# A change to a kernel

A Trainium2 kernel in raw Bass. Each change is traced through the code before it is run; then its result is given, and at the end why.

## The reference

~~~python
import numpy as np
import jax
import jax.numpy as jnp
def _softmax(x, axis=-1):
    return jax.nn.softmax(x, axis=axis)
def _gelu(x):
    return jax.nn.gelu(x, approximate=True)
def _silu(x):
    return jax.nn.silu(x)
def _sigmoid(x):
    return jax.nn.sigmoid(x)
def _layernorm(x, axis=-1, eps=1e-05):
    m = jnp.mean(x, axis=axis, keepdims=True)
    v = jnp.var(x, axis=axis, keepdims=True)
    return (x - m) / jnp.sqrt(v + eps)
def _scatter_add(tgt, idx, src, axis=0):
    return tgt.at[idx].add(src)
def _segment_sum(src, seg, n):
    return jax.ops.segment_sum(src, seg, n)
kernel_name = 'mk_adaln_d1_jaxref_r4_b2f533'
def setup_inputs(seed: int=0):
    np.random.seed(seed)
    _w = jnp.asarray
    def _L0_attn_setup():
        import jax, jax.numpy as jnp
        import numpy as np
        D_MODEL = 256
        NUM_HEADS = 16
        D_K = D_MODEL // NUM_HEADS
        THETA = 10000.0
        NEG_INF = -1000000000.0
        def _rope(x, positions):
            half = D_K // 2
            inv_freq = 1.0 / THETA ** (jnp.arange(0, D_K, 2, dtype=jnp.float32) / D_K)
            angles = positions.astype(jnp.float32)[:, None] * inv_freq
            cos, sin = (jnp.cos(angles), jnp.sin(angles))
            xe = x[..., 0::2]
            xo = x[..., 1::2]
            re = xe * cos - xo * sin
            ro = xe * sin + xo * cos
            return jnp.stack([re, ro], axis=-1).reshape(x.shape).astype(x.dtype)
        key = jax.random.key(seed)
        ks = jax.random.split(key, 5)
        sigma = np.sqrt(2.0 / (D_MODEL + D_MODEL))
        x = jax.random.normal(ks[0], (2, 512, D_MODEL), dtype=jnp.float32)
        mk = lambda k: (sigma * jax.random.normal(k, (D_MODEL, D_MODEL))).astype(jnp.float32)
        return {'x': x, 'Wq': mk(ks[1]), 'bq': jnp.zeros((D_MODEL,), jnp.float32), 'Wk': mk(ks[2]), 'bk': jnp.zeros((D_MODEL,), jnp.float32), 'Wv': mk(ks[3]), 'bv': jnp.zeros((D_MODEL,), jnp.float32), 'Wo': mk(ks[4]), 'bo': jnp.zeros((D_MODEL,), jnp.float32), 'token_positions': jnp.arange(512, dtype=jnp.int64) if jax.config.jax_enable_x64 else jnp.arange(512, dtype=jnp.int32)}
    _L0_attn_in = _L0_attn_setup()
    def _L0_ffn_setup():
        import jax, jax.numpy as jnp
        import numpy as np
        B, S, D = (4, 512, 256)
        E, F = (8, 1024)
        key = jax.random.key(seed)
        ks = jax.random.split(key, 5)
        x = jax.random.normal(ks[0], (B, S, D), dtype=jnp.float32)
        switch_w = jax.random.normal(ks[1], (D, E), dtype=jnp.float32) * D ** (-0.5)
        switch_b = jnp.zeros((E,), dtype=jnp.float32)
        w1 = jax.random.normal(ks[2], (E, D, F), dtype=jnp.float32) * D ** (-0.5)
        b1 = jnp.zeros((E, F), dtype=jnp.float32)
        w2 = jax.random.normal(ks[3], (E, F, D), dtype=jnp.float32) * F ** (-0.5)
        b2 = jnp.zeros((E, D), dtype=jnp.float32)
        return {'x': x, 'switch_w': switch_w, 'switch_b': switch_b, 'w1': w1, 'b1': b1, 'w2': w2, 'b2': b2}
    _L0_ffn_in = _L0_ffn_setup()
    _L0_c = _w((lambda *s: np.random.randn(*s).astype(np.float32) * 0.05)(8, 256))
    _L0_wmod = _w((lambda *s: np.random.randn(*s).astype(np.float32) * 0.05)(256, 6 * 256) * 256 ** (-0.5))
    _d = {'L0_attn_x': _L0_attn_in['x'], 'L0_attn_Wq': _L0_attn_in['Wq'], 'L0_attn_bq': _L0_attn_in['bq'], 'L0_attn_Wk': _L0_attn_in['Wk'], 'L0_attn_bk': _L0_attn_in['bk'], 'L0_attn_Wv': _L0_attn_in['Wv'], 'L0_attn_bv': _L0_attn_in['bv'], 'L0_attn_Wo': _L0_attn_in['Wo'], 'L0_attn_bo': _L0_attn_in['bo'], 'L0_attn_token_positions': _L0_attn_in['token_positions'], 'L0_ffn_switch_w': _L0_ffn_in['switch_w'], 'L0_ffn_switch_b': _L0_ffn_in['switch_b'], 'L0_ffn_w1': _L0_ffn_in['w1'], 'L0_ffn_b1': _L0_ffn_in['b1'], 'L0_ffn_w2': _L0_ffn_in['w2'], 'L0_ffn_b2': _L0_ffn_in['b2'], 'L0_c': _L0_c, 'L0_wmod': _L0_wmod}
    _x0 = _d['L0_attn_x']
    _d['L0_attn_x'] = jax.random.normal(jax.random.fold_in(jax.random.key(seed), 1), (8, 512, 256), dtype=_x0.dtype)
    del _x0
    return _d
def reference(L0_attn_x, L0_attn_Wq, L0_attn_bq, L0_attn_Wk, L0_attn_bk, L0_attn_Wv, L0_attn_bv, L0_attn_Wo, L0_attn_bo, L0_attn_token_positions, L0_ffn_switch_w, L0_ffn_switch_b, L0_ffn_w1, L0_ffn_b1, L0_ffn_w2, L0_ffn_b2, L0_c, L0_wmod):
    def _L0_attn_ref(x, Wq, bq, Wk, bk, Wv, bv, Wo, bo, token_positions):
        import jax, jax.numpy as jnp
        import numpy as np
        D_MODEL = 256
        NUM_HEADS = 16
        D_K = D_MODEL // NUM_HEADS
        THETA = 10000.0
        NEG_INF = -1000000000.0
        def _rope(x, positions):
            half = D_K // 2
            inv_freq = 1.0 / THETA ** (jnp.arange(0, D_K, 2, dtype=jnp.float32) / D_K)
            angles = positions.astype(jnp.float32)[:, None] * inv_freq
            cos, sin = (jnp.cos(angles), jnp.sin(angles))
            xe = x[..., 0::2]
            xo = x[..., 1::2]
            re = xe * cos - xo * sin
            ro = xe * sin + xo * cos
            return jnp.stack([re, ro], axis=-1).reshape(x.shape).astype(x.dtype)
        B, S, D = x.shape
        Q = x @ Wq.T + bq
        K = x @ Wk.T + bk
        V = x @ Wv.T + bv
        def split_heads(t):
            return t.reshape(B, S, NUM_HEADS, D_K).transpose(0, 2, 1, 3)
        Q, K, V = (split_heads(Q), split_heads(K), split_heads(V))
        pos = jnp.arange(S)
        Q = _rope(Q, pos)
        K = _rope(K, pos)
        scale = 1.0 / jnp.sqrt(jnp.float32(D_K))
        scores = jnp.einsum('bhqd,bhkd->bhqk', Q, K) * scale
        causal = jnp.tril(jnp.ones((S, S), dtype=bool))
        scores = jnp.where(causal, scores, NEG_INF)
        weights = jax.nn.softmax(scores, axis=-1)
        attn = jnp.einsum('bhqk,bhkd->bhqd', weights, V)
        concat = attn.transpose(0, 2, 1, 3).reshape(B, S, D)
        return concat @ Wo.T + bo
    def _L0_ffn_ref(x, switch_w, switch_b, w1, b1, w2, b2):
        import jax, jax.numpy as jnp
        import numpy as np
        B, S, D = (4, 512, 256)
        E, F = (8, 1024)
        b, s, d = x.shape
        t = x.reshape(-1, d)
        logits = t @ switch_w + switch_b
        route_prob = jax.nn.softmax(logits, axis=-1)
        route_prob_max = jnp.max(route_prob, axis=-1)
        routes = jnp.argmax(route_prob, axis=-1)
        out = jnp.zeros_like(t)
        n_experts = w1.shape[0]
        for e in range(n_experts):
            h = jax.nn.gelu(t @ w1[e] + b1[e])
            y = h @ w2[e] + b2[e]
            mask = (routes == e)[:, None]
            out = jnp.where(mask, y, out)
        out = out * route_prob_max[:, None]
        return out.reshape(b, s, d)
    x = L0_attn_x
    mod = (_silu(L0_c) @ L0_wmod).reshape(L0_c.shape[0], 6, 1, -1)
    sa, ca, ga, sb, cb, gb = (mod[:, 0], mod[:, 1], mod[:, 2], mod[:, 3], mod[:, 4], mod[:, 5])
    ga = (2 * (ga >= 0) - 1) * jnp.maximum(jnp.abs(ga), 0.25)
    gb = (2 * (gb >= 0) - 1) * jnp.maximum(jnp.abs(gb), 0.25)
    h = _layernorm(x, axis=-1) * (1 + ca) + sa
    x = x + ga * _L0_attn_ref(h, L0_attn_Wq, L0_attn_bq, L0_attn_Wk, L0_attn_bk, L0_attn_Wv, L0_attn_bv, L0_attn_Wo, L0_attn_bo, L0_attn_token_positions)
    h = _layernorm(x, axis=-1) * (1 + cb) + sb
    x = x + gb * _L0_ffn_ref(h, L0_ffn_switch_w, L0_ffn_switch_b, L0_ffn_w1, L0_ffn_b1, L0_ffn_w2, L0_ffn_b2)
    return x
_drawn_inputs = setup_inputs
def setup_inputs(seed=0):
    import zlib
    import numpy as np
    out = dict(_drawn_inputs(seed))
    spreads = {'L0_attn_bq': (0.0, 0.8),
     'L0_attn_bk': (0.0, 2.0),
     'L0_attn_bv': (0.0, 0.314),
     'L0_attn_bo': (0.0, 0.313),
     'L0_ffn_switch_b': (0.0, 0.426),
     'L0_ffn_b1': (0.0, 0.8),
     'L0_ffn_b2': (0.0, 0.8)}
    factors = {}
    for name, (base, spread) in spreads.items():
        noise = np.random.default_rng([zlib.crc32(name.encode()), seed]).standard_normal(out[name].shape)
        drawn = base * np.exp(spread * noise) if base else spread * noise
        out[name] = jnp.asarray(drawn.astype(out[name].dtype))
    for name, factor in factors.items():
        out[name] = (out[name] * factor).astype(out[name].dtype)
    return out
~~~

## The kernel

This version passes the check below. Parts that the changes do not touch are left out, as marked.

~~~python
import concourse.bass as bass
from concourse import mybir
from contextlib import ExitStack, nullcontext
from math import prod
F32 = mybir.dt.float32
F16 = mybir.dt.float16
BF16 = mybir.dt.bfloat16
I32 = mybir.dt.int32
ALU = mybir.AluOpType
ACT = mybir.ActivationFunctionType
AX = mybir.AxisListType
B, S, D = 8, 512, 256
H = 16
DK = D // H
P = 128
QT = S // P
NT = B * QT
KC = D // P
E, F = 8, 1024
NSLOT_T = NT + E
# ... lines 21 to 24 left out
HW = 64
NEG = -1.0e30
ROUND = 1.5 * 2.0 ** 23
SCALE = 1.0 / DK ** 0.5
# ... lines 29 to 34 stand in the diff
        n = min(2, S // length(blk)) if length(blk) * 2 <= S else 1
        for first in range(0, 2, n):
            for j in range(2):
                out.append((blk, first, n, j))
    return out
MAX_SHOTS = shots(lambda qt: P * (qt + 1))
EXP_SHOTS = shots(lambda kb: S - P * kb)
# ... lines 42 to 44 left out
def ge(eng, sem, count):
    if isinstance(count, int) and count <= 0:
        return
    eng.wait_ge(sem, count)
def build(nc, x, wq, bq, wk, bk, wv, bv, wo, bo, switch_w, switch_b, w1, b1, w2, b2, c, wmod,
          rope_cos, rope_sin, out):
    with ExitStack() as whole:
        sems = {}
        def sem(name):
# ... lines 54 to 61 stand in the diff
        logits = sb("logits", [P, NT, E])
        mod_t = sb("mod_t", [P, 6 * KC, B])
# ... lines 64 to 96 stand in the diff
        def bank(name):
            return ctx.enter_context(nc.psum_tensor(name, [P, 512], F32))
# ... lines 99 to 121 left out
        gated = sb("gated", [P, D])
# ... lines 123 to 144 left out
        mod_m = prob[0:B, 1, 2560:2560 + 2 * D].rearrange("p (g d) -> p g d", g=2)
        BR = 4 * D // 64
# ... lines 147 to 153 stand in the diff
        w_loaded, wo_loaded, mod_loaded, c_loaded = sem("w_loaded"), sem("wo_loaded"), sem("mod_loaded"), sem("c_loaded")
        bias_loaded, rope_loaded = sem("bias_loaded"), sem("rope_loaded")
        bias_spread = sem("bias_spread")
        masks_done = sem("masks_done")
# ... lines 158 to 163 stand in the diff
        xt_ps, ht_done, qk_ps, v_ps = sem("xt_ps"), sem("ht_done"), sem("qk_ps"), sem("v_ps")
        rope_done, rot_done, hi_done, lo_done = (sem("rope_done"), sem("rot_done"), sem("hi_done"),
                                                 sem("lo_done"))
# ... lines 167 to 199 left out
        def _(sp):
# ... lines 201 to 217 left out
            sp.dma_start(gates_dram.rearrange("g (b d) -> b g d", b=B), mod_r).then_inc(gates_saved, 16)
            sp.wait_ge(gates_saved, 16)
            sp.dma_start(gate_a[:, :, :].rearrange("p b d -> p (b d)"), gates_dram[0].partition_broadcast(P)).then_inc(gates_loaded, 16)
# ... lines 221 to 223 left out
            def swap_xr(b, half, k):
                sp.wait_ge(x1_done, QT * (b - 1))
# ... lines 226 to 231 stand in the diff
                    load_xs(2 * k + half + 1, 1 - half)
                    swap_xr(2 * k + half, half, k)
# ... lines 234 to 236 left out
            for half in range(2):
                b = B - 2 + half
                sp.wait_ge(x1_done, QT * (b + 1))
# ... lines 240 to 245 stand in the diff
            nc.gpsimd.memset(ident16[:, :], 0.0).then_inc(masks_done, 1)
            nc.gpsimd.memset(ident_b[:, :], 0.0).then_inc(masks_done, 1)
            nc.gpsimd.memset(causal[:, :, :], 0.0).then_inc(masks_done, 1)
            pool.wait_ge(masks_done, 4)
            for m in (ident, ident16, ident_b):
# ... lines 251 to 267 left out
            def rotate(T, par, t):
# ... lines 269 to 271 left out
                nc.gpsimd.tensor_tensor(rot[:, :], rot_a[:, :], rot_b[:, :], ALU.add).then_inc(rot_done, 1)
# ... lines 273 to 297 left out
        def _(pe):
            mm = nc.tensor.matmul
# ... lines 300 to 349 left out
            def q_transposes(T, par, t, ps):
                pe.wait_ge(hi_done, 2 * T + 2)
# ... lines 352 to 363 left out
            def max_scores(V, par, g, s):
                qt, first, n, j = MAX_SHOTS[s]
# ... lines 366 to 372 left out
                for m in range(n):
                    mm(ps_max[j][:, m * L:(m + 1) * L], q_t[:, par, 2 * g + first + m, qt * P:(qt + 1) * P],
                       k_t[:, par, j, 2 * g + first + m, 0:L], start=(m == 0), stop=False,
                       skip_group_check=True)
                o = ps_max[j][:, 0:n * L].rearrange("p (m l) -> p m l", m=n)[:, :, L - P:L]
                mm(o, ident_b[:, :], causal[:, 0:n, :], start=False, stop=True,
                   skip_group_check=True).then_inc(max_ps, 1)
# ... lines 380 to 388 left out
            def scores(U, par, g, s):
                kb, first, n, j = EXP_SHOTS[s]
# ... lines 391 to 395 left out
                for m in range(n):
                    last = mm(ps_sc[j][:, m * L:(m + 1) * L], k_t[:, par, j, 2 * g + first + m, kb * P:(kb + 1) * P],
                              q_t[:, par, 2 * g + first + m, kb * P:S], start=(m == 0), stop=(m == n - 1),
                              skip_group_check=True)
# ... lines 400 to 507 left out
        def _(act):
# ... lines 509 to 539 left out
            def exps(U, half, s):
                kb, first, n, j = EXP_SHOTS[s]
# ... lines 542 to 587 left out
        def _(dve):
            done = [0]
            def link(ins):
                done[0] += 1
                ins.then_inc(setup_chain, 1)
                dve.wait_ge(setup_chain, done[0])
# ... lines 594 to 604 left out
            def zeros(par):
                for j in range(2):
                    rows = slice(HW * (1 - j), HW * (2 - j))
# ... lines 608 to 642 left out
            def rope(T, t, ps=ps_b):
# ... lines 644 to 648 left out
                b2 = rot_b[:, :].rearrange("p (h d two) -> p h d two", two=2, d=DK // 2)
# ... lines 650 to 664 left out
            def keep_kt(T, par, t, ps=ps_a):
                dve.wait_ge(aug_ps, 2 * T + 2)
                nc.vector.tensor_copy(k_t[HW:P, par, 1, :, t * P:(t + 1) * P],
                                      ps[HW:P, :].bitcast(F16).rearrange("p (m q) -> p m q", q=P)).then_inc(kt2_kept, 1)
            def maxima(V, half, s):
                qt, first, n, j = MAX_SHOTS[s]
# ... lines 671 to 675 left out
            def negated(V, half, par, g):
                dve.wait_ge(max_done, NSHOT * V + NSHOT)
                q_v = q_aug[:, par, :, :].rearrange("p t (h w) -> p t h w", w=HW)
                nc.vector.tensor_scalar(q_v[:, :, HG * g:HG * (g + 1), 3 * DK], row_max[:, half, :, :],
                                        -1.0, None, ALU.mult).then_inc(negmax_done, 1)
            def divide(W, par, g):
# ... lines 682 to 685 left out
                nc.vector.tensor_tensor(att[:, par, :, HG * DK * g:HG * DK * (g + 1)].rearrange("p t (c d) -> p t c d", c=HG),
                                        sums[:, :, :, 0:DK], recip[:, :, :, None].to_broadcast([P, QT, HG, DK]),
                                        ALU.mult).then_inc(att_done, 1)
            def residual(X, b, par, t, load_count):
                if t == 0:
                    dve.wait_ge(xr_loaded[par], load_count)
                dve.wait_ge(o_ps, X + 1)
                gate = gate_a[:, b, :] if isinstance(b, int) else gate_a[:, bass.ds(b, 1), :].rearrange("p b d -> p (b d)")
                nc.vector.tensor_tensor(gated[:, :], ps_nd[:, KC * P:KC * P + D], gate, ALU.mult).then_inc(gated_done, 1)
                dve.wait_ge(gated_done, X + 1)
                nc.vector.tensor_tensor(xr[:, par, t, :], xr[:, par, t, :], gated[:, :], ALU.add).then_inc(x1_done, 1)
# ... lines 697 to 731 left out
            def unit(i, n):
# ... lines 733 to 763 left out
                if has(i, n + LEAD + 1):
                    with when(dve, i, n + LEAD + 1):
# ... lines 766 to 768 left out
                        modulate(T + 1, bass.ds(b_t, 1))
                if has_t:
                    with when(dve, i, n + LEAD):
                        keep_kt(T, *place(n + LEAD))
            all_units(dve, unit)
# ... lines 774 to 781 stand in the diff
        def bank(name):
            return ctx.enter_context(nc.psum_tensor(name, [P, 512], F32))
        x1 = sb("x1", [P, 2, QT, D])
        rows = sb("rows", [P, 2, QT, 2 * D], F16)
# ... lines 786 to 798 left out
        ps_logit, ps_rank, ps_token = bank("ps_logit"), bank("ps_rank"), bank("ps_token")
# ... lines 800 to 803 left out
        iota_i = sb("iota_i", [P, NSLOT_T])
        ecmp = sb("ecmp", [P, NSLOT_T, E])
        ahead = sb("ahead", [P, P])
        ones = sb("ones", [P, P])
        small = sb("small", [P, 512])
        top, denom, prob_max, first = (small[:, n * NT:(n + 1) * NT] for n in range(4))
        tiles_of, tiles_a, tiles_b, start_of = (small[:, 128 + n * E:128 + (n + 1) * E] for n in range(4))
# ... lines 811 to 817 stand in the diff
        in_row = h_t[:, :, :, :].rearrange("p a c s -> p (a c s)").bitcast(F16)[:, 0:NT * P].rearrange("p (t r) -> p t r", r=P)
        spare = x1[:, :, :, :].rearrange("p a t d -> p (a t d)").bitcast(F16)
        in_tile = spare[:, 0:NT * NSLOT_T].rearrange("p (t j) -> p t j", j=NSLOT_T)
# ... lines 821 to 828 stand in the diff
        rows_stored = [sem("c_rows_stored0"), sem("c_rows_stored1")]
        raw_loaded, raw_scaled, w_hi_done, w_lo_done = ([sem(f"{n}{c}") for c in range(4)] for n in
                                                        ("raw_loaded", "raw_scaled", "w_hi_done", "w_lo_done"))
        half_set, gate_done, gate_saved = sem("c_half_set"), sem("c_gate_done"), sem("c_gate_saved")
        slots_found = sem("c_slots_found")
# ... lines 834 to 839 left out
        hi_done, lo_done, logit_kept = sem("c_hi_done"), sem("c_lo_done"), sem("c_logit_kept")
# ... lines 841 to 871 left out
        def _(sp):
            for b in range(2):
                sp.dma_start(x1[:, b, :, :], x1_v[b]).then_inc(x1_loaded[b], 16)
            sp.dma_start(b2_f[:, :], b2.rearrange("e (c p) -> (e c) p", p=P)).then_inc(b2_split_in, 16)
            sp.dma_start(sw[:, :, :], switch_w.rearrange("(c p) e -> p c e", p=P)).then_inc(small_in, 16)
            sp.dma_start(sw_b[:, :], switch_b.partition_broadcast(P)).then_inc(small_in, 16)
            sp.dma_start(b1_nat[:, :], b1.rearrange("e (f p) -> (e f) p", p=P)).then_inc(small_in, 16)
# ... lines 879 to 881 left out
            for n in range(3):
                sp.dma_start(b2_parts[n:n + 1, :].rearrange("a (r p) -> a r p", p=P), b2_s[:, n, :]).then_inc(b2_spread, 16)
            def next_chunk(e, c):
                sp.wait_ge(w_lo_done[c], e + 1)
# ... lines 886 to 892 stand in the diff
                    sp.wait_ge(xh, QT * (b + 1))
                    sp.dma_start(x1[:, u, :, :], x1_v[b + 2]).then_inc(x1_loaded[u], 16)
                if not isinstance(b, int) or b:
                    store_rows(b - 1, 1 - u)
                    e, half = before(i, u)
                    for c in (2 * half, 2 * half + 1):
                        next_chunk(e, c)
            batches(sp, step)
            store_rows(B - 1, 1)
# ... lines 902 to 908 stand in the diff
                    next_chunk(e, c)
            sp.wait_ge(gate_saved, 16)
            sp.wait_ge(b2_spread, 48)
            for u in range(2):
                sp.wait_ge(rows_stored[u], 16 * (B // 2))
# ... lines 914 to 922 stand in the diff
            def low_half(e, c, scaled_before):
                pool.wait_ge(raw_scaled[c], scaled_before + 1)
                nc.gpsimd.tensor_tensor(chunk(w1_lo, w2_lo, e, c), staged(c), chunk(w1_hi, w2_hi, e, c),
                                        ALU.subtract).then_inc(w_lo_done[c], 1)
            def step(i, u):
                if not (last(i) and u):
                    rstd_of(2 * i + u + 1)
                low_half(i, 2 * u + 1, i)
# ... lines 931 to 938 left out
            nc.gpsimd.memset(ahead[:, :], 1.0).then_inc(iotas, 1)
            pool.wait_ge(iotas, 9)
            nc.gpsimd.affine_select(out=ahead[:, :], in_=ahead[:, :], compare_op=ALU.is_gt, fill=0.0, base=0,
                                    pattern=[[1, P]], channel_multiplier=-1).then_inc(iotas, 1)
            rstd_of(0)
            batches(pool, step)
            with pool.Fori(E // 2, E - 1) as e:
                for c in range(W_CHUNKS):
# ... lines 947 to 955 stand in the diff
        def _(pe):
            mm = nc.tensor.matmul
            pe.wait_ge(small_in, 48)
            nc.tensor.transpose(ps_rank[:, 0:E * F // P], b1_nat[:, :], ident[0:E * F // P, 0:E * F // P]).then_inc(b1_ps, 1)
            def normed(b):
                for t in range(QT):
                    pe.wait_ge(xh, QT * b + t + 1)
                    for k in range(KC):
                        done = nc.tensor.transpose(ps_xt[k][:, t * P:(t + 1) * P], xhat[:, t, k * P:(k + 1) * P], ident[:, :])
                done.then_inc(xt_ps, 1)
            def step(i, u):
                b = 2 * i + u
                pe.wait_ge(ht_done, KC * b + KC)
                for t in range(QT):
                    for k in range(KC):
                        at = (t % 2) * D + k * P
                        done = nc.tensor.transpose(ps_row[t // 2][:, at:at + P], h_t[:, u, k, t * P:(t + 1) * P], ident[:, :])
                    if t % 2:
                        done.then_inc(row_ps, 1)
                if not (last(i) and u):
                    normed(b + 1)
                ge(pe, logit_kept, b)
                for t in range(QT):
                    for k in range(KC):
                        done = mm(ps_logit[:, t * E:(t + 1) * E], h_t[:, u, k, t * P:(t + 1) * P], sw[:, k, :],
                                  start=(t == 0 and k == 0), stop=(k == KC - 1), skip_group_check=True)
                done.then_inc(logit_ps, 1)
# ... lines 983 to 989 left out
            mm(ps_rank[:, NT * E:2 * NT * E], ones[:, :], flat, start=False, stop=True, skip_group_check=True).then_inc(rank_ps, 1)
# ... lines 991 to 996 left out
        def _(act):
            act.wait_ge(b1_ps, 1)
            nc.scalar.activation(b1_t[:, :, :].rearrange("p e f -> p (e f)"), ps_rank[:, 0:E * F // P], ACT.Copy).then_inc(b1_kept, 1)
            def high_half(e, c, scale_raw):
                act.wait_ge(raw_loaded[c], 16 * e + 16)
                nc.scalar.activation(chunk(w1_hi, w2_hi, e, c), staged(c), ACT.Copy, scale=W_SCALE).then_inc(w_hi_done[c], 1)
# ... lines 1003 to 1005 left out
            def step(i, u):
                b = 2 * i + u
                ge(act, rows_stored[u], 16 * i)
                for q in range(2):
                    act.wait_ge(row_ps, 2 * b + q + 1)
                    nc.scalar.activation(rows[:, u, 2 * q:2 * q + 2, 0:D], ps_row[q][:, :].rearrange("p (t d) -> p t d", t=2),
                                         ACT.Copy).then_inc(hi_done, 1)
                for c in (2 * u, 2 * u + 1):
                    high_half(i, c, c % 2 == 1)
                act.wait_ge(logit_ps, b + 1)
                nc.scalar.activation(logits[:, bass.ds(QT * b, QT), :].rearrange("p t e -> p (t e)"), ps_logit[:, 0:QT * E],
                                     ACT.Copy).then_inc(logit_kept, 1)
# ... lines 1018 to 1026 left out
        def _(dve):
            def statistics(b, par, load_count):
                dve.wait_ge(x1_loaded[par], load_count)
# ... lines 1030 to 1037 left out
                nc.vector.tensor_scalar(var_eps[:, :], mean_var[:, :, 1], LN_EPS, None, ALU.add).then_inc(var, 1)
            def low_rows(b, par):
                for q in range(2):
                    dve.wait_ge(hi_done, 2 * b + q + 1)
                    pair = rows[:, par, 2 * q:2 * q + 2, :]
                    nc.vector.tensor_tensor(pair[:, :, D:2 * D], ps_row[q][:, :].rearrange("p (t d) -> p t d", t=2),
                                            pair[:, :, 0:D], ALU.subtract).then_inc(lo_done, 1)
# ... lines 1045 to 1049 left out
            def step(i, u):
                b = 2 * i + u
                dve.wait_ge(rs, b + 1)
                for t in range(QT):
                    nc.vector.tensor_scalar(xhat[:, t, :], x1[:, u, t, :], mean_var[:, t, 0:1], rstd[:, t:t + 1],
                                            ALU.subtract, ALU.mult).then_inc(xh, 1)
                if not (last(i) and u):
                    statistics(b + 1, 1 - u, 16 * (i + (u + 1) // 2 + 1))
                if not isinstance(b, int) or b:
                    e, half = before(i, u)
                    low_half(e, 2 * half)
                    low_rows(b - 1, 1 - u)
                dve.wait_ge(xt_ps, b + 1)
                for k in range(KC):
                    nc.vector.tensor_scalar(h_t[:, u, k, :], ps_xt[k][:, :],
                                            mod_t[:, 4 * KC + k, bass.ds(b, 1)], mod_t[:, 3 * KC + k, bass.ds(b, 1)],
                                            ALU.mult, ALU.add).then_inc(ht_done, 1)
# ... lines 1067 to 1081 left out
            def link(ins):
                done[0] += 1
                ins.then_inc(chain, 1)
                dve.wait_ge(chain, done[0])
            tt, ts, red = nc.vector.tensor_tensor, nc.vector.tensor_scalar, nc.vector.tensor_reduce
# ... lines 1087 to 1092 left out
            tt(shifted, logits[:, :, :], top_b, ALU.subtract).then_inc(shifted_done, 1)
# ... lines 1094 to 1096 left out
            ins = tt(onehot, iota_e, first[:, :, None].to_broadcast([P, NT, E]), ALU.is_equal)
            ins.then_inc(onehot_done, 1)
# ... lines 1099 to 1101 left out
            ts(gate_p, prob_max, 1.0 / W_SCALE, None, ALU.mult).then_inc(gate_done, 1)
# ... lines 1103 to 1107 left out
            step = 1
            while step < NT:
                nc.vector.tensor_copy(b2_[:, 0:step, :], a[:, 0:step, :]).then_inc(chain, 1)
# ... lines 1111 to 1118 left out
            step = 1
            while step < E:
                nc.vector.tensor_copy(tb[:, 0:step], ta[:, 0:step]).then_inc(chain, 1)
# ... lines 1122 to 1141 left out
            link(tt(in_tile, slot_tile[:, :, None].to_broadcast([P, NT, NSLOT_T]),
                    iota_s[:, None, :].to_broadcast([P, NT, NSLOT_T]), ALU.is_equal))
            tt(parts[:, :, 0, :], in_tile, tile_no[:, :, None].to_broadcast([P, NT, NSLOT_T]), ALU.mult).then_inc(tables_done, 1)
            ts(parts[:, :, 1, :], in_tile, iota_p[:, :], None, ALU.mult).then_inc(tables_done, 1)
            dve.wait_ge(token_ps, 1)
            link(ts(empty, ps_token[:, 0:NSLOT_T], 0.0, float(2 * NT * P), ALU.is_equal, ALU.mult))
            link(nc.vector.scalar_tensor_tensor(out=token_f, in0=ps_token[:, 0:NSLOT_T], scalar=float(P), in1=empty,
# ... lines 1149 to 1167 stand in the diff
        hid_lo = sb("hid_lo", [P, 2, FC, P], F16)
        y = sb("y", [P, 2, D])
        scale3 = sb("scale3", [3, P], BF16)
# ... lines 1171 to 1323 stand in the diff
        "w2": "L0_ffn_w2", "b2": "L0_ffn_b2", "c": "L0_c", "wmod": "L0_wmod"}
def rope_tables():
    import numpy as np
    inv_freq = np.float32(1.0) / np.float32(10000.0) ** (np.arange(0, DK, 2, dtype=np.float32) / np.float32(DK))
    angles = (np.arange(S, dtype=np.float32)[:, None] * inv_freq.astype(np.float32)).astype(np.float64)
# ... lines 1329 to 1344 left out
~~~

## The check

Each version is built for the chip and then run in the instruction-level simulator with its race detector on. The run must end, and the outputs must be finite and agree with the reference within bounds. A version can fail by a data race, a semaphore race, a deadlock, NaN or inf, wrong values, a read of memory that it has not written, or a refusal by the build. The simulator fills memory that was never written with NaN and refuses most reads of bytes that still belong to an earlier tile.

## Change 1, to the kernel above

~~~diff
--- before.py
+++ after.py
@@ -29,6 +29,9 @@
 LN_EPS = 1e-5
 ADA_MIN = 0.25
 LEAD = 5
+ROW = 3 * D + 4
+AT_X1, AT_GATE, AT_P = D, 2 * D, 3 * D
+NB = 4
 def shots(length):
     out = []
     for blk in range(QT):
@@ -54,8 +57,7 @@
             if name not in sems:
                 sems[name] = whole.enter_context(nc.semaphore(name))
             return sems[name]
-        x1_dram = nc.dram_tensor("x1_dram", [B * S, D + 1], F32, kind="Internal").ap()
-        h_dram = nc.dram_tensor("h_dram", [B * S, 2 * D], F16, kind="Internal").ap()
+        row_dram = nc.dram_tensor("row_dram", [B * S, ROW], F32, kind="Internal").ap()
         gates_dram = nc.dram_tensor("gates_dram", [2, B * D], F32, kind="Internal").ap()
         def sb(name, shape, dt=F32):
             return whole.enter_context(nc.sbuf_tensor(name, shape, dt))
@@ -64,33 +66,25 @@
         ident = sb("ident", [P, P])
         ident16 = sb("ident16", [P, P], F16)
         attention_part(nc, sem, x, wq, bq, wk, bk, wv, bv, wo, bo, c, wmod, rope_cos, rope_sin,
-                       x1_dram, gates_dram, mod_t, ident, ident16)
+                       row_dram, gates_dram, mod_t, ident, ident16)
         w1_hi, w1_lo = (sb(n, [P, E, KC, F], F16) for n in ("w1_hi", "w1_lo"))
         w2_hi, w2_lo = (sb(n, [P, E, F // P, D], F16) for n in ("w2_hi", "w2_lo"))
         b1_t = sb("b1_t", [P, E, F // P])
         b2_parts = sb("b2_parts", [3, E * D], BF16)
         token = sb("token", [P, NSLOT_T], I32)
-        gate_row = sb("gate_row", [P, NSLOT_T], I32)
         tile_e = sb("tile_e", [P, NSLOT_T], I32)
-        rows = sb("slot_rows", [P, 2, 2 * D], F16)
-        slot_x1 = sb("slot_x1", [P, 2, D + 1])
-        slot_gate = sb("slot_gate", [P, 2, D])
+        slots = sb("slots", [P, NB, ROW])
         def of_slots(table, j):
             return bass.IndirectOffsetOnAxis(ap=table[:, j:j + 1], axis=0)
-        def fetch_rows(j):
-            nc.gpsimd.indirect_dma_start(rows[:, j % 2, :], None, h_dram, of_slots(token, j), bounds_check=NT * P - 1,
-                                         oob_is_err=False).then_inc(sem(f"rows_loaded{j % 2}"), 16)
-        def fetch_x1(j):
-            nc.gpsimd.indirect_dma_start(slot_x1[:, j % 2, :], None, x1_dram, of_slots(token, j), bounds_check=NT * P - 1,
-                                         oob_is_err=False).then_inc(sem(f"x1_fetched{j % 2}"), 16)
-            nc.gpsimd.indirect_dma_start(slot_gate[:, j % 2, :], None, gates_dram.rearrange("g (b d) -> (g b) d", d=D),
-                                         of_slots(gate_row, j)).then_inc(sem(f"gate_fetched{j % 2}"), 16)
-        route_part(nc, sem, x1_dram, h_dram, w1, b1, w2, b2, switch_w, switch_b, logits, mod_t, ident,
-                   w1_hi, w1_lo, w2_hi, w2_lo, b1_t, b2_parts, token, gate_row, tile_e, rows, slot_x1, fetch_rows)
+        def fetch(j):
+            nc.gpsimd.indirect_dma_start(slots[:, j % NB, :], None, row_dram, of_slots(token, j), bounds_check=NT * P - 1,
+                                         oob_is_err=False).then_inc(sem(f"slot_loaded{j % NB}"), 16)
+        route_part(nc, sem, row_dram, w1, b1, w2, b2, switch_w, switch_b, logits, mod_t, ident,
+                   w1_hi, w1_lo, w2_hi, w2_lo, b1_t, b2_parts, token, tile_e, slots, fetch)
         expert_part(nc, sem, ident16, w1_hi, w1_lo, w2_hi, w2_lo, b1_t, b2_parts, token, tile_e,
-                    rows, slot_x1, slot_gate, of_slots, fetch_rows, fetch_x1, out)
+                    slots, of_slots, fetch, out)
 def attention_part(nc, sem, x, wq, bq, wk, bk, wv, bv, wo, bo, c, wmod, rope_cos, rope_sin,
-                   x1_dram, gates_dram, mod_t, ident, ident16):
+                   row_dram, gates_dram, mod_t, ident, ident16):
     with ExitStack() as ctx:
         def sb(name, shape, dt=F32):
             return ctx.enter_context(nc.sbuf_tensor(name, shape, dt))
@@ -147,7 +141,7 @@
         bias_f, bias_rest = sb("bias_f", [BR, 64]), sb("bias_rest", [BR, 64])
         bias_parts = sb("bias_parts", [BR, 3, 64], BF16)
         x_v = x.rearrange("b (t p) d -> b p t d", p=P)
-        x1_v = x1_dram[:, 0:D].rearrange("(b t p) d -> b p t d", t=QT, p=P)
+        x1_v = row_dram[:, AT_X1:AT_X1 + D].rearrange("(b t p) d -> b p t d", t=QT, p=P)
         xs_loaded = [sem("xs_loaded0"), sem("xs_loaded1")]
         xr_loaded = [sem("xr_loaded0"), sem("xr_loaded1")]
         x1_stored = [sem("x1_stored0"), sem("x1_stored1")]
@@ -158,6 +152,7 @@
         wt_ps, wt_kept, c_exp_done, silu_done = sem("wt_ps"), sem("wt_kept"), sem("c_exp_done"), sem("silu_done")
         ct_ps, ct_kept, mod_ps, mod_kept = sem("ct_ps"), sem("ct_kept"), sem("mod_ps"), sem("mod_kept")
         gates_ps, gates_done, gates_saved = sem("gates_ps"), sem("gates_done"), sem("gates_saved")
+        gate_rows_saved = sem("gate_rows_saved")
         gates_loaded, bias_split, setup_chain = sem("gates_loaded"), sem("bias_split"), sem("setup_chain")
         stats_done, rstd_done, xhat_done = sem("stats_done"), sem("rstd_done"), sem("xhat_done")
         mv_done, var_done = sem("mv_done"), sem("var_done")
@@ -226,6 +221,8 @@
                 sp.dma_start(x1_v[b - 2], xr[:, half, :, :]).then_inc(x1_stored[half], 16)
                 sp.wait_ge(x1_stored[half], 16 * k)
                 sp.dma_start(xr[:, half, :, :], x_v[b]).then_inc(xr_loaded[half], 16)
+            sp.dma_start(row_dram[:, AT_GATE:AT_GATE + D].rearrange("(b s) d -> b s d", b=B),
+                         gates_dram[1].rearrange("(b d) -> b d", b=B)[:, None, :].to_broadcast([B, S, D])).then_inc(gate_rows_saved, 16)
             load_xs(2, 0)
             with sp.Fori(1, B // 2 - 1) as k:
                 for half in range(2):
@@ -240,6 +237,7 @@
                 sp.dma_start(x1_v[b], xr[:, half, :, :]).then_inc(x1_stored[half], 16)
             for half in range(2):
                 sp.wait_ge(x1_stored[half], 16 * (B // 2))
+            sp.wait_ge(gate_rows_saved, 16)
         @block.gpsimd
         def _(pool):
             nc.gpsimd.memset(ident[:, :], 0.0).then_inc(masks_done, 1)
@@ -774,8 +772,8 @@
             divide(NU - 1, *place(NU - 1))
             for X in range(NT - QT, NT):
                 residual(X, B - 1, *place(X), 16 * (B // 2))
-def route_part(nc, sem, x1_dram, h_dram, w1, b1, w2, b2, switch_w, switch_b, logits, mod_t, ident,
-               w1_hi, w1_lo, w2_hi, w2_lo, b1_t, b2_parts, token, gate_row, tile_e, rows_0, slot_x1, fetch_rows):
+def route_part(nc, sem, row_dram, w1, b1, w2, b2, switch_w, switch_b, logits, mod_t, ident,
+               w1_hi, w1_lo, w2_hi, w2_lo, b1_t, b2_parts, token, tile_e, slots, fetch):
     with ExitStack() as ctx:
         def sb(name, shape, dt=F32):
             return ctx.enter_context(nc.sbuf_tensor(name, shape, dt))
@@ -811,7 +809,7 @@
         slot_f = small[:, 160:160 + NT]
         expert_f = small[:, 192:192 + NSLOT_T]
         slot_row, slot_tile = small[:, 256:256 + NT], small[:, 288:288 + NT]
-        token_f, empty, batch_f = (small[:, 320 + n * NSLOT_T:320 + (n + 1) * NSLOT_T] for n in range(3))
+        token_f, empty = (small[:, 320 + n * NSLOT_T:320 + (n + 1) * NSLOT_T] for n in range(2))
         gate_p = small[:, 440:440 + NT]
         iota_r, iota_s, tile_no = sb("iota_r", [P, P]), sb("iota_s", [P, NSLOT_T]), sb("tile_no", [P, NT])
         iota_p = sb("iota_p", [P, 1])
@@ -821,8 +819,8 @@
         parts = spare[:, NT * NSLOT_T:3 * NT * NSLOT_T].rearrange("p (t a j) -> p t a j", a=2, j=NSLOT_T)
         BR = E * D // P
         b2_f, b2_rest, b2_s = sb("b2_f", [BR, P]), sb("b2_rest", [BR, P]), sb("b2_s", [BR, 3, P], BF16)
-        x1_v = x1_dram[:, 0:D].rearrange("(b t p) d -> b p t d", t=QT, p=P)
-        h_v = h_dram.rearrange("(b t p) d -> b p t d", t=QT, p=P)
+        x1_v = row_dram[:, AT_X1:AT_X1 + D].rearrange("(b t p) d -> b p t d", t=QT, p=P)
+        h_v = row_dram[:, 0:D].rearrange("(b t p) d -> b p t d", t=QT, p=P)
         w1_v = w1.rearrange("e (c p) f -> e p c f", p=P)
         w2_v = w2.rearrange("e (f p) d -> e p f d", p=P)
         x1_loaded = [sem("c_x1_loaded0"), sem("c_x1_loaded1")]
@@ -886,7 +884,7 @@
                 load_chunk(sp, e + 1, c)
             def store_rows(b, u):
                 sp.wait_ge(lo_done, 2 * b + 2)
-                sp.dma_start(h_v[b], rows[:, u, :, :]).then_inc(rows_stored[u], 16)
+                sp.dma_start(h_v[b], rows[:, u, :, :].bitcast(F32)).then_inc(rows_stored[u], 16)
             def step(i, u):
                 b = 2 * i + u
                 if not last(i):
@@ -902,7 +900,7 @@
             for c in (2, 3):
                 next_chunk(B // 2 - 1, c)
             sp.wait_ge(gate_done, 1)
-            sp.dma_start(x1_dram[:, D:D + 1].rearrange("(t p) o -> p (t o)", p=P), gate_p,
+            sp.dma_start(row_dram[:, AT_P:AT_P + 1].rearrange("(t p) o -> p (t o)", p=P), gate_p,
                          allow_slow_non_contiguous=True).then_inc(gate_saved, 16)
             with sp.Fori(E // 2, E - 1) as e:
                 for c in range(W_CHUNKS):
@@ -914,9 +912,8 @@
         @block.gpsimd
         def _(pool):
             nc.gpsimd.memset(neg_half[:, :], -0.5).then_inc(half_set, 1)
-            nc.gpsimd.memset(rows_0[:, :, :], 0.0).then_inc(half_set, 1)
-            nc.gpsimd.memset(slot_x1[:, :, :], 0.0).then_inc(half_set, 1)
-            pool.wait_ge(half_set, 3)
+            nc.gpsimd.memset(slots[:, :, :], 0.0).then_inc(half_set, 1)
+            pool.wait_ge(half_set, 2)
             def rstd_of(b):
                 pool.wait_ge(var, b + 1)
                 nc.gpsimd.tensor_tensor(rstd[:, :], var_eps[:, :], neg_half[:, :], ALU.pow).then_inc(rs, 1)
@@ -947,9 +944,10 @@
                     low_half(e, c, e if c % 2 else e - E // 2)
             for u in range(2):
                 pool.wait_ge(rows_stored[u], 16 * (B // 2))
-            pool.wait_ge(slots_found, 2)
-            for j in range(2):
-                fetch_rows(j)
+            pool.wait_ge(gate_saved, 16)
+            pool.wait_ge(slots_found, 1)
+            for j in range(NB):
+                fetch(j)
             for c in (0, 2):
                 low_half(E - 1, c, E // 2 - 1)
         @block.tensor
@@ -1149,19 +1147,17 @@
                                                 op0=ALU.mult, op1=ALU.add))
             link(tt(token_f, token_f, ps_token[:, NSLOT_T:2 * NSLOT_T], ALU.add))
             ts(token[:, :], token_f, -float(P), None, ALU.add).then_inc(slots_found, 1)
-            link(ts(batch_f, ps_token[:, 0:NSLOT_T], 1.0 / QT, -1.0 / QT - (QT - 1) / (2 * QT), ALU.mult, ALU.add))
-            link(ts(batch_f, batch_f, ROUND, None, ALU.add))
-            ts(gate_row[:, :], batch_f, float(B) - ROUND, None, ALU.add).then_inc(slots_found, 1)
             for c in (1, 3):
                 low_half(E - 1, c)
 def expert_part(nc, sem, ident16, w1_hi, w1_lo, w2_hi, w2_lo, b1_t, b2_parts, token, tile_e,
-                rows, slot_x1, slot_gate, of_slots, fetch_rows, fetch_x1, out):
+                slots, of_slots, fetch, out):
     with ExitStack() as ctx:
         def sb(name, shape, dt=F32):
             return ctx.enter_context(nc.sbuf_tensor(name, shape, dt))
         def bank(name):
             return ctx.enter_context(nc.psum_tensor(name, [P, 512], F32))
         FC = F // P
+        HF = FC // 2
         tok_t = sb("tok_t", [P, 2, 2, KC, P], F16)
         hid = sb("hid", [P, 2, FC, P])
         hid_hi = sb("hid_hi", [P, 2, FC, P], F16)
@@ -1171,153 +1167,128 @@
         ps_x = bank("ps_x")
         ps_h = [[bank(f"ps_h{a}{b}") for b in range(2)] for a in range(2)]
         ps_y = [bank("ps_y0"), bank("ps_y1")]
-        rows_loaded = [sem("rows_loaded0"), sem("rows_loaded1")]
+        slot_loaded = [sem(f"slot_loaded{n}") for n in range(NB)]
         scale_done = sem("scale_done")
         x_ps, x_kept, h_ps, gelu_done = sem("f_x_ps"), sem("f_x_kept"), sem("f_h_ps"), sem("f_gelu")
         hi_done, lo_done, y_ps, y_kept = sem("f_hi"), sem("f_lo"), sem("f_y_ps"), sem("f_y_kept")
         y_stored = [sem("y_stored0"), sem("y_stored1")]
-        x1_fetched = [sem("x1_fetched0"), sem("x1_fetched1")]
-        gate_fetched = [sem("gate_fetched0"), sem("gate_fetched1")]
         gated = sem("l_gated")
         out_rows = out.rearrange("b s d -> (b s) d")
         NJ = NSLOT_T - 1
         block = ctx.enter_context(nc.Block())
-        def steps(eng, step):
-            step(0, 0, first=True)
-            with eng.Fori(0, (NJ - 1) // 2) as i:
-                for u in range(2):
-                    step(2 * i + u + 1, (u + 1) % 2)
+        def loads_before(j):
+            return 16 * (j // NB + 1)
         @block.gpsimd
         def _(pool):
             nc.gpsimd.memset(scale3[:, :], W_SCALE).then_inc(scale_done, 1)
-            def store_y(j):
+            for j in range(NJ):
                 pool.wait_ge(y_kept, j + 1)
+                if j + NB < NJ:
+                    fetch(j + NB)
                 nc.gpsimd.indirect_dma_start(out_rows, of_slots(token, j), y[:, j % 2, :], None, bounds_check=NT * P - 1,
                                              oob_is_err=False).then_inc(y_stored[j % 2], 16)
-            for j in range(2):
-                fetch_x1(j)
-            for j in range(2, NSLOT_T):
-                pool.wait_ge(x_ps, j - 1)
-                fetch_rows(j)
-                if j >= 3:
-                    store_y(j - 3)
-                    fetch_x1(j - 1)
-            for j in range(NJ - 2, NJ):
-                store_y(j)
             pool.wait_ge(y_stored[0], 16 * ((NJ + 1) // 2))
             pool.wait_ge(y_stored[1], 16 * (NJ // 2))
         @block.tensor
         def _(pe):
             mm = nc.tensor.matmul
-            def transposes(j, half, load_count):
-                pe.wait_ge(rows_loaded[half], load_count)
+            def expert_of(j):
+                return pe.value_load(tile_e[0:1, j:j + 1], min_val=0, max_val=E - 1)
+            def transposes(j):
+                pe.wait_ge(slot_loaded[j % NB], loads_before(j))
                 ge(pe, x_kept, j)
                 for n in range(2 * KC):
                     last = nc.tensor.transpose(ps_x[:, :].bitcast(F16)[:, n * P:(n + 1) * P],
-                                               rows[:, half, n * P:(n + 1) * P], ident16[:, :])
+                                               slots[:, j % NB, 0:D].bitcast(F16)[:, n * P:(n + 1) * P], ident16[:, :])
                 last.then_inc(x_ps, 1)
-            def product1(j, half, e, q):
+            def product1(j, e, q):
                 if q == 0:
                     pe.wait_ge(x_kept, j + 1)
-                for q in (q,):
-                    for f in range(q * FC // 2, (q + 1) * FC // 2):
-                        o = ps_h[half][q][:, (f % (FC // 2)) * P:(f % (FC // 2) + 1) * P]
-                        n = 0
-                        for k in range(KC):
-                            for w, parts in ((w1_hi, (0, 1)), (w1_lo, (0,))):
-                                for part in parts:
-                                    last = mm(o, w[:, bass.ds(e, 1), k, f * P:(f + 1) * P].rearrange("p e f -> p (e f)"), tok_t[:, half, part, k, :],
-                                              start=(n == 0 and f % (FC // 2) == 0), stop=(n == 3 * KC - 1),
-                                              skip_group_check=True)
-                                    n += 1
-                    last.then_inc(h_ps, 1)
-            def product2(j, half, e):
-                pe.wait_ge(hi_done, 2 * j + 2)
-                pe.wait_ge(lo_done, 2 * j + 2)
-                mm(ps_y[half][:, 0:D], scale3[:, :], b2_parts[:, bass.ds(e * D, D)], start=True, stop=False)
+                ge(pe, gelu_done, 2 * (j - 2) + q + 1)
+                for f in range(q * HF, (q + 1) * HF):
+                    o = ps_h[j % 2][q][:, (f % HF) * P:(f % HF + 1) * P]
+                    n = 0
+                    for k in range(KC):
+                        for w, parts in ((w1_hi, (0, 1)), (w1_lo, (0,))):
+                            for part in parts:
+                                last = mm(o, w[:, bass.ds(e, 1), k, f * P:(f + 1) * P].rearrange("p e f -> p (e f)"),
+                                          tok_t[:, j % 2, part, k, :], start=(n == 0 and f % HF == 0),
+                                          stop=(n == 3 * KC - 1), skip_group_check=True)
+                                n += 1
+                last.then_inc(h_ps, 1)
+            def product2(j, e):
+                ge(pe, y_kept, j - 1)
                 for f in range(FC):
+                    if f % HF == 0:
+                        pe.wait_ge(hi_done, 2 * j + f // HF + 1)
+                        pe.wait_ge(lo_done, 2 * j + f // HF + 1)
+                    if f == 0:
+                        mm(ps_y[j % 2][:, 0:D], scale3[:, :], b2_parts[:, bass.ds(e * D, D)], start=True, stop=False)
                     for a, w in ((hid_hi, w2_hi), (hid_lo, w2_hi), (hid_hi, w2_lo)):
-                        last = mm(ps_y[half][:, 0:D], a[:, half, f, :], w[:, bass.ds(e, 1), f, :].rearrange("p e d -> p (e d)"),
+                        last = mm(ps_y[j % 2][:, 0:D], a[:, j % 2, f, :], w[:, bass.ds(e, 1), f, :].rearrange("p e d -> p (e d)"),
                                   start=False, stop=(f == FC - 1 and w is w2_lo))
                 last.then_inc(y_ps, 1)
             pe.wait_ge(scale_done, 1)
-            transposes(0, 0, 16)
-            e0 = pe.value_load(tile_e[0:1, 0:1], min_val=0, max_val=E - 1)
-            product1(0, 0, e0, 0)
-            transposes(1, 1, 16)
-            product1(0, 0, e0, 1)
-            def steps_of(i, count):
-                _, e = nc.values_load_multi_w_load_instructions(tile_e[0:1, bass.ds(UNROLL * i, count + 1)],
-                                                                engines=[mybir.EngineType.PE], min_val=0, max_val=E - 1)
-                for u in range(count):
-                    j, half = UNROLL * i + u + 1, (u + 1) % 2
-                    product1(j, half, e[u + 1], 0)
-                    transposes(j + 1, 1 - half, 16 * (UNROLL // 2 * i + (u + 2) // 2 + 1))
-                    product1(j, half, e[u + 1], 1)
-                    product2(j - 1, 1 - half, e[u])
-            UNROLL = 8
-            with pe.Fori(0, (NJ - 1) // UNROLL) as i:
-                steps_of(i, UNROLL)
-            if (NJ - 1) % UNROLL:
-                steps_of((NJ - 1) // UNROLL, (NJ - 1) % UNROLL)
-            e = pe.value_load(tile_e[0:1, NJ - 1:NJ], min_val=0, max_val=E - 1)
-            product2(NJ - 1, 0, e)
+            transposes(0)
+            e = expert_of(0)
+            product1(0, e, 0)
+            transposes(1)
+            product1(0, e, 1)
+            for j in range(1, NJ):
+                ahead = expert_of(j)
+                product1(j, ahead, 0)
+                if j + 1 < NJ:
+                    transposes(j + 1)
+                product1(j, ahead, 1)
+                product2(j - 1, e)
+                e = ahead
+            product2(NJ - 1, e)
         @block.scalar
         def _(act):
-            def keep_x(j, half):
+            def keep_x(j):
                 act.wait_ge(x_ps, j + 1)
-                nc.scalar.activation(tok_t[:, half, :, :, :].rearrange("p a k m -> p (a k m)"),
+                nc.scalar.activation(tok_t[:, j % 2, :, :, :].rearrange("p a k m -> p (a k m)"),
                                      ps_x[:, :].bitcast(F16)[:, 0:2 * KC * P], ACT.Copy).then_inc(x_kept, 1)
-            def gelu(j, half, e):
+            def gelu(j, e):
                 for f in range(FC):
-                    q = f // (FC // 2)
-                    if f % (FC // 2) == 0:
+                    q = f // HF
+                    if f % HF == 0:
                         act.wait_ge(h_ps, 2 * j + q + 1)
-                    ins = nc.scalar.activation(hid[:, half, f, :], ps_h[half][q][:, (f % (FC // 2)) * P:(f % (FC // 2) + 1) * P],
+                        ge(act, lo_done, 2 * (j - 2) + q + 1)
+                    ins = nc.scalar.activation(hid[:, j % 2, f, :], ps_h[j % 2][q][:, (f % HF) * P:(f % HF + 1) * P],
                                                ACT.Gelu_apprx_tanh, bias=b1_t[:, bass.ds(e, 1), f], scale=1.0 / W_SCALE)
-                    if f % (FC // 2) == FC // 2 - 1:
+                    if f % HF == HF - 1:
                         ins.then_inc(gelu_done, 1)
-            keep_x(0, 0)
-            e0 = act.value_load(tile_e[0:1, 0:1], min_val=0, max_val=E - 1)
-            keep_x(1, 1)
-            gelu(0, 0, e0)
-            with act.Fori(0, (NJ - 1) // 2) as i:
-                for u in range(2):
-                    j = 2 * i + u + 1
-                    e = act.value_load(tile_e[0:1, bass.ds(j, 1)], min_val=0, max_val=E - 1)
-                    keep_x(j + 1, u)
-                    gelu(j, (u + 1) % 2, e)
+            keep_x(0)
+            for j in range(NJ):
+                e = act.value_load(tile_e[0:1, j:j + 1], min_val=0, max_val=E - 1)
+                if j + 1 < NJ:
+                    keep_x(j + 1)
+                gelu(j, e)
         @block.vector
         def _(dve):
-            def halves(j, half):
+            def halves(j):
                 for q in range(2):
                     dve.wait_ge(gelu_done, 2 * j + q + 1)
-                    sl = slice(q * FC // 2, (q + 1) * FC // 2)
-                    nc.vector.tensor_copy(hid_hi[:, half, sl, :], hid[:, half, sl, :]).then_inc(hi_done, 1)
+                    ge(dve, y_ps, j - 1)
+                    sl = slice(q * HF, (q + 1) * HF)
+                    nc.vector.tensor_copy(hid_hi[:, j % 2, sl, :], hid[:, j % 2, sl, :]).then_inc(hi_done, 1)
                     dve.wait_ge(hi_done, 2 * j + q + 1)
-                    nc.vector.tensor_tensor(hid_lo[:, half, sl, :], hid[:, half, sl, :], hid_hi[:, half, sl, :],
+                    nc.vector.tensor_tensor(hid_lo[:, j % 2, sl, :], hid[:, j % 2, sl, :], hid_hi[:, j % 2, sl, :],
                                             ALU.subtract).then_inc(lo_done, 1)
-            def keep_y(j, half, fetched):
+            def keep_y(j):
                 dve.wait_ge(y_ps, j + 1)
-                dve.wait_ge(x1_fetched[half], fetched)
-                dve.wait_ge(gate_fetched[half], fetched)
-                nc.vector.scalar_tensor_tensor(out=y[:, half, :], in0=ps_y[half][:, 0:D], scalar=slot_x1[:, half, D:D + 1],
-                                               in1=slot_gate[:, half, :], op0=ALU.mult, op1=ALU.mult).then_inc(gated, 1)
+                ge(dve, y_stored[j % 2], 16 * (j // 2))
+                nc.vector.scalar_tensor_tensor(out=y[:, j % 2, :], in0=ps_y[j % 2][:, 0:D], scalar=slots[:, j % NB, AT_P:AT_P + 1],
+                                               in1=slots[:, j % NB, AT_GATE:AT_GATE + D], op0=ALU.mult, op1=ALU.mult).then_inc(gated, 1)
                 dve.wait_ge(gated, j + 1)
-                nc.vector.tensor_tensor(y[:, half, :], y[:, half, :], slot_x1[:, half, 0:D], ALU.add).then_inc(y_kept, 1)
-            halves(0, 0)
-            halves(1, 1)
-            keep_y(0, 0, 16)
-            halves(2, 0)
-            keep_y(1, 1, 16)
-            with dve.Fori(1, (NJ - 1) // 2) as i:
-                for u in range(2):
-                    j = 2 * i + u + 1
-                    halves(j, (u + 1) % 2)
-                    dve.wait_ge(y_stored[u], 16 * i)
-                    keep_y(j - 1, u, 16 * i + 16)
-            dve.wait_ge(y_stored[0], 16 * ((NJ - 1) // 2))
-            keep_y(NJ - 1, 0, 16 * ((NJ + 1) // 2))
+                nc.vector.tensor_tensor(y[:, j % 2, :], y[:, j % 2, :], slots[:, j % NB, AT_X1:AT_X1 + D],
+                                        ALU.add).then_inc(y_kept, 1)
+            for j in range(NJ):
+                halves(j)
+                if j:
+                    keep_y(j - 1)
+            keep_y(NJ - 1)
 _INS = {"x": "L0_attn_x", "wq": "L0_attn_Wq", "bq": "L0_attn_bq", "wk": "L0_attn_Wk", "bk": "L0_attn_bk",
         "wv": "L0_attn_Wv", "bv": "L0_attn_bv", "wo": "L0_attn_Wo", "bo": "L0_attn_bo",
         "switch_w": "L0_ffn_switch_w", "switch_b": "L0_ffn_switch_b", "w1": "L0_ffn_w1", "b1": "L0_ffn_b1",
~~~

### Trace

1. Hunks, in order.
 - Constants: `ROW = 3 * D + 4` = 772, `AT_X1` 256, `AT_GATE` 512, `AT_P` 768, `NB = 4`.
 - DRAM: `x1_dram` and `h_dram` become `row_dram` [4096, 772] F32.
 - `build`: `rows`, `slot_x1`, `slot_gate` and `gate_row` become `slots` [P, 4, 772]. Three fetches become `fetch(j)` on `slot_loaded{j % 4}`.
 - Attention: `x1_v` moves to columns 256..511. A broadcast DMA fills columns 512..767 and increments `gate_rows_saved`.
 - Route: `h_v` moves to columns 0..255, the store takes a bitcast, and `gate_p` goes to column 768. Waits change to `half_set` 2, `gate_saved` 16 and `slots_found` 1. Four fetches are issued. The `batch_f` lines go.
 - Expert: all loops are unrolled over j = 0..38, with new `ge` waits for buffer reuse.

2. Row layout. `rows` [P, 2, QT, 512] F16, with one half bitcast, is [P, 4, 256] F32. That matches `h_v[b]`. The reader takes `slots[:, j % NB, 0:D].bitcast(F16)`, 512 F16 values, hi then lo as before. Could a pair of F16 values look like an F32 NaN? The upper half would have to be at least 0x7F80, while a finite F16 ends at 0x7BFF. It cannot.

3. Gate rows. The source `gates_dram[1]` viewed as [8, 1, 256] is broadcast to [8, 512, 256], and the destination has the same shape. The removed code indexed row `B + batch`, which is the same half of `gates_dram`. `sp.wait_ge(gates_saved, 16)` stands earlier on SP, and the Trainium skill's DMA page says that the full count means the data has landed. The outer dim 8 gives 8 engines and about 512 one-KiB runs each, far under 65,535. `sp.wait_ge(gate_rows_saved, 16)` closes it before the block ends.

4. Do unordered DMAs now collide in `row_dram`? The gate broadcast (512..767) runs beside x1 stores (256..511). In the route part h stores (0..255) run beside x1 loads of later batches. The columns are disjoint, so no byte is shared. `gate_p` writes column 768 alone.

5. Who writes what `fetch` reads? Columns 0..255 come from `store_rows`; the pool waits for `rows_stored[u]` at 64 for both halves. Columns 256..511 and 512..767 were finished in the attention block. Column 768 is covered by `pool.wait_ge(gate_saved, 16)`. Columns 769..771 have no writer: `AT_P:AT_P + 1` is one column wide. The indirect DMA copies whole 772-element rows, so twelve unwritten bytes per row, NaN in the simulator, land in `slots[:, n, 769:772]`. The compute reads are `0:D`, `AT_P:AT_P + 1`, `AT_GATE:AT_GATE + D` and `AT_X1:AT_X1 + D`, the highest ending at 769. No engine reads the padding and `out` never receives it. What remains is whether a DMA that merely carries these bytes is refused; the Trainium skill does not say.

6. Route waits. `half_set` now gets two printed increments and the wait is 2. `slots_found` keeps the increment on `token`, which is what `of_slots(token, j)` needs. `gate_saved` comes from SP after `gate_done`, which DVE sets before the slot search; the pool waits only after its weight loop, and SP stores the gate before its own loop. No cycle appears. The `slots` memset precedes `pool.wait_ge(half_set, 2)`, so fetches land after it, and out-of-bounds rows hold zeros or older finite data.

7. Slot reuse. `fetch(j + 4)` follows `pool.wait_ge(y_kept, j + 1)`. The `y_kept` increment is on the second operation of `keep_y(j)`, the last reader of slot j % 4. The first reader already finished, since `gated` is waited for. `transposes(j)` finished long before, through `x_ps`. Values of `loads_before`: j = 0 gives 16, j = 4 gives 32, j = 38 gives 160; slot 2 holds j = 2, 6, ..., 38, ten loads. Each semaphore has one load in flight. `keep_y` has no direct wait on `slot_loaded`, but its `y_ps` wait goes back through `lo_done`, `gelu_done`, `h_ps`, `x_kept` and `x_ps` to PE's wait.

8. Buffers of two in the expert part.
 - `ps_h[j % 2][q]`: `ge(pe, gelu_done, 2 * (j - 2) + q + 1)`; at j = 2, q = 0 this is 1, the right half.
 - `hid`: `ge(act, lo_done, 2 * (j - 2) + q + 1)`, and `lo_done` follows the hi copy, which DVE waits for.
 - `hid_hi`, `hid_lo`: `ge(dve, y_ps, j - 1)` means product2(j - 2) has ended.
 - `ps_y`: `ge(pe, y_kept, j - 1)` means keep_y(j - 2) has ended.
 - `y`: `ge(dve, y_stored[j % 2], 16 * (j // 2))`; j = 2 needs 16, the store of j = 0. The final pool waits are 320 for twenty even stores and 304 for nineteen odd ones.
 - `tok_t`: keep_x(j) follows transposes(j), issued after product1(j - 2); the skill's tensor page says matmuls complete in program order.
 - `ps_x`: `ge(pe, x_kept, j)`.

9. Deadlock at a middle trip, j = 10. PE's product1(10) needs gelu(8), then transposes(11) needs the load issued after keep_y(7), then product2(9) needs halves(9) and y_kept 8. ACT's gelu(8) runs after keep_x(9), whose transposes were issued in trip 8. DVE order is halves(9), keep_y(8), halves(10), keep_y(9). halves(10) needs y_ps 9, which is product2(8), issued in trip 9. keep_y(7) needs product2(7), issued in trip 8. Every wait points backwards. At j = 38 transposes(39) is skipped and keep_x(39) likewise, so the counts agree.

10. Operands. `scalar_tensor_tensor` has one PSUM input, and its pointer scalar and in1 are SBUF F32 starting at the same partition. Transposes take F16 in and F16 PSUM out, 1 KiB of a bank. The bias matmul keeps `start=True` and now follows the first hi/lo wait.

11. Space and registers. `slots` takes 12,352 B against 6,312 B removed, so 6,040 B of growth per partition. The persistent tensors sum to about 147 KiB; the route tensors are partly left out, so no total can be formed. PE and ACT each make 39 `value_load` calls now; the register limit is not stated.

12. Weighing. Ordering, counts and layout hold. The riskiest access is the copying of unwritten columns 769..771; it closes only on the fact that no consumer line reaches past `AT_P:AT_P + 1`. If the simulator objects to carrying NaN through a DMA, the first failure would come at `fetch(0)`. Register and space pressure are smaller doubts. The forecast leans narrowly to a pass.

Verdict before the run: it passes the check (chance of passing: 56 in 100).

### Result

The version produced NaN or inf.

~~~text
NonfiniteError: row_dram has 384 nan elements, 0.38860103626943004% of the runs that the gather moves
~~~

## Why change 1 failed

Another version passed the same check. Against the failing version:

~~~diff
--- before.py
+++ after.py
@@ -29,7 +29,7 @@
 LN_EPS = 1e-5
 ADA_MIN = 0.25
 LEAD = 5
-ROW = 3 * D + 4
+ROW = 3 * D + 1
 AT_X1, AT_GATE, AT_P = D, 2 * D, 3 * D
 NB = 4
 def shots(length):
~~~

The change sets `ROW = 3 * D + 4`, which is 772, and allocates `row_dram` as `[B * S, ROW]`. The writers cover columns 0..255 (`h_v`), 256..511 (`x1_v`), 512..767 (the gate broadcast) and 768 (`AT_P:AT_P + 1`). Columns 769, 770 and 771 have no writer, so the simulator holds NaN there.

`fetch(j)` gathers whole rows of 772 from `row_dram` into `slots[:, j % NB, :]`. The message counts what that gather moves: 128 rows of 3 unwritten elements are 384, and 384 of 128 × 772 = 98,816 is 0.3886 %, the printed share. So a single gather of 128 valid rows is refused, likely the first, `fetch(0)`.

The rule comes from the message: a gather that carries NaN is an error, even if nothing computes with it.

The repair, `ROW = 3 * D + 1`, makes a row 769 wide, so it ends with the gate probability and every column has a writer. That cures the cause, since the unwritten bytes no longer exist.

A chip would not be harmed. The compute reads of `slots` stop at `AT_P:AT_P + 1`, and the store to `out` takes `y`, so the padding would only have been copied. The old kernel had no padding: `x1_dram` was D + 1 wide and `h_dram` 2 * D, all of it written.

The trace in hindsight. Step 5 found the exact place: "Columns 769..771 have no writer", carried by the gather as NaN into `slots`. It then let the verdict rest on "No engine reads the padding", and step 12 repeated that the access "closes only on the fact that no consumer line reaches past `AT_P:AT_P + 1`". That assumes a DMA is not itself a reader. The gather reads `row_dram`, and the stated check fills unwritten memory with NaN, fails a read of memory not written, and fails on NaN or inf. With `ROW` at 772 and the last writer ending at 769, the printed code and that check already gave a failure on every schedule, met at the first fetch.

The other steps recount correctly: the 160 of `loads_before(38)`, the final waits of 320 and 304, the 12,352 against 6,312 bytes, and the order at j = 10. The passing version differs only in `ROW`, so the ordering that those steps close stands in a version that passed.

To carry over. When several DRAM tensors are merged into one padded row that a DMA gathers whole, compare the row width with the union of the written columns. Under this check the gather itself counts as the reader, even where no engine uses the padding.
